# A change to a kernel

A Trainium2 kernel in raw Bass. Each change is traced through the code before it is run; then its result is given, and at the end why.

## The inputs

The reference program's inputs, by name, type and shape:

~~~text
x: float32 [16, 56, 512]
ctx_4096: float32 [16, 1500, 512]
L0_attn_norm_w: float32 [512]
L0_attn_in_proj_w: float32 [18560, 512]
L0_attn_conv_w: float32 [10240, 4]
L0_attn_conv_b: float32 [10240]
L0_attn_dt_bias: float32 [128]
L0_attn_A_log: float32 [128]
L0_attn_Dp: float32 [128]
L0_attn_gnorm_w: float32 [8192]
L0_attn_out_proj_w: float32 [512, 8192]
L0_ffn_W_base: float32 [512, 512]
L0_ffn_b_base: float32 [512]
L0_ffn_W_router: float32 [8, 512]
L0_ffn_lora_A: float32 [8, 16, 512]
L0_ffn_lora_B: float32 [8, 512, 16]
~~~

## The kernel

This version passes the check below. Parts that the changes do not touch are left out, as marked.

~~~python
import concourse.bass as bass
from concourse import mybir
from contextlib import ExitStack
f32 = mybir.dt.float32
f32r = mybir.dt.float32r
ALU = mybir.AluOpType
ACT = mybir.ActivationFunctionType
AX = mybir.AxisListType
P = 128
SEQS, LEN, DM = 16, 56, 512
TOK = SEQS * LEN
PAD = 64
PAIRS = SEQS // 2
HALF = TOK // 2
KT = DM // P
TT = TOK // P
GROUPS, HEADS, HD = 8, 128, 64
# ... lines 18 to 22 left out
KJ, KP = 12, 125
KR, KB = 3, 4
RING = 6
UNIT = KB * DM
SQ, NB = 32, 16
LOWEST = -3.0e38
EXP, RANK = 8, 16
# ... lines 30 to 32 left out
SUB = 32
# ... lines 34 to 38 left out
def layer_kernel(nc, A):
    ctx = ExitStack()
    with ctx:
# ... lines 42 to 45 left out
        def sem(name):
            return ctx.enter_context(nc.semaphore(name))
        acc = sb("acc", [P, TT, DM])
        ident = sb("ident", [P, P])
# ... lines 50 to 67 left out
        hid = sb("hid", [P, 2, SEQS * PAD], f32, mix)
# ... lines 69 to 73 left out
        cs_j = sb("cs_j", [P, PAIRS, HEADS], f32, mix)
        dt_j = sb("dt_j", [P, PAIRS, HEADS], f32, mix)
        conv_w = sb("conv_w", [P, CONVS, TAPS], f32, mix)
        yg = sb("yg", [P, 2, TOK], f32, mix)
        sq = sb("sq", [P, TOK], f32, mix)
        sqsum = sb("sqsum", [P, TOK], f32, mix)
# ... lines 80 to 82 left out
        causal = sb("causal", [P, LEN], f32, mix)
        causal_hi = sb("causal_hi", [P, LEN], f32, mix)
# ... lines 85 to 88 left out
        part = sb("part", [P, TT, DM], f32, mix)
# ... lines 90 to 99 left out
        own = sb("own", [P, SUB], f32, mix)
        picked = sb("picked", [P, TT, SUB], f32, mix)
        ssq = sb("ssq", [P, TT], f32, mix)
        spare = part[:].rearrange("p t d -> p (t d)")
        cs_all, dt_all = spare[:, 0:SEQS * PAD], spare[:, SEQS * PAD:2 * SEQS * PAD]
# ... lines 105 to 109 left out
        qT = sb("qT", [P, KT, 4, P], f32, att)
# ... lines 111 to 114 left out
        x2T = sb("x2T", [P, KT, P], f32, att)
        wbT = sb("wbT", [P, KT, DM], f32, att)
        waT = sb("waT", [P, KT, P + EXP], f32, att)
# ... lines 118 to 122 left out
        widths = dict(
            nmax=1, esum=1, rsum=1, mv2=2, var2=1, rstd2=1, mv3=2, var3=1, rstd3=1,
            lg=8, nlm=1, le=8, lsum=1, lr=1, pr=8, v1=1, k1=8, km1=1, oh1=8, p2=8, v2=1, k2=8, km2=1,
            sel=8, top=8, tsum=1, tr=1, wgt=8, st2=6, st3=6)
# ... lines 127 to 131 left out
        bank = pb("bank", [P, 8, 512])
        proj = [bank[:, 0:2, :], bank[:, 2:4, :]]
        yt = bank[:, 4:6, :]
        ob = bank[:, 6:8, :]
        scores = bank[:, 0:4, 0:KJ * SQ]
        turn = bank[:, 4, :]
        pv = bank[:, 5, :]
        ffn = bank[:, 6, :]
        misc = bank[:, 7, :]
        cs_dram = nc.dram_tensor("cs_scratch", (2, HEADS, PAIRS, LEN), f32).ap()
        names = """params_loaded dtw_loaded consts_set pool_step sqs_done ms0_set r0_set h_scaled
            hT_done h_evac_hi h_evac_lo dtw_hi dtw_lo dt_proj dt_act dt_dve cs_stored cst_done cst_evac
# ... lines 144 to 150 stand in the diff
            hw_done hw_tr hw_evac ffn_done ffn_read var3_done rstd3_done out_ready dstep""".split()
        s = {n: sem(n) for n in names}
        w_loaded = [sem(f"w_loaded{i}") for i in range(3)]
# ... lines 154 to 160 stand in the diff
            if isinstance(g, int):
                if per * g + k > 0:
                    eng.wait_ge(semaphore, per * g + k)
            else:
                eng.wait_ge(semaphore, g * per + k)
        def within(g, c):
            return not isinstance(g, int) or 0 <= g * CT + c < GROUPS * CT
        def has_group(g):
            return not isinstance(g, int) or g < GROUPS
        def w_exists(g, idx):
            return not isinstance(g, int) or g * WT + idx < GROUPS * WT
        def seqs(ap):
            return ap.rearrange("p (b i) -> p b i", b=SEQS)
        def bank_seqs(t):
            return t.rearrange("p h (b i) -> p (h b) i", i=PAD)[:, :, 0:LEN]
        def every_other(ap, b):
            return ap.rearrange("p (q b) i -> p b q i", b=2)[:, b]
        def real(ap):
            return ap.rearrange("p (b i) -> p b i", b=SEQS)[:, :, 0:LEN]
# ... lines 180 to 186 left out
        def x1_pieces(u):
            return sum(1 + ((2 * u + q) * LEN // P != ((2 * u + q + 1) * LEN - 1) // P) for q in range(2))
# ... lines 189 to 194 left out
        def over_groups(eng, body):
            for g in range(GROUPS):
                body(g)
# ... lines 198 to 205 stand in the diff
                             (conv_b[:], A["conv_b"]), (gnorm[:], A["gnorm"]),
                             (skip[0:HD, :], A["skip"][0:1, :].broadcast_to([HD, GROUPS * CT])),
                             (skip[HD:P, :], A["skip"][1:2, :].broadcast_to([HD, GROUPS * CT]))):
                sp.dma_start(dst, src).then_inc(s["params_loaded"], 16)
            def load_w(g, idx):
                if not w_exists(g, idx):
                    return
                wait(sp, s["w_low"], WT, g, idx - 2)
                sp.dma_start(w_raw[:, idx % 3, :], A["w_in"][g * WT + idx, :, :]
                             ).then_inc(w_loaded[idx % 3], 16)
            def load_wo(g, c):
                if not within(g, c):
                    return
                wait(sp, s["wo_low"], CT, g, c - 1)
                if isinstance(g, int) and g == 0 and c == 0:
                    sp.wait_ge(s["dtw_lo"], 1)
                sp.dma_start(wo_raw[:, c % 2, :], A["w_out"][g * CT + c, :, :]).then_inc(wo_loaded[c % 2], 16)
            def load_cs(g, c):
                if not within(g, c):
                    return
                wait(sp, s["m_done"], CT, g, c - 3)
                for half in range(2):
                    src = cs_dram[half, bass.ds(g * 16 + 2 * c, 2), :, :].rearrange("h p i -> (h p i)")
                    sp.dma_start(decay[PAD * half:PAD * half + LEN, c % 4, :],
                                 src.unsqueeze(0).broadcast_to([LEN, TOK])).then_inc(cs_loaded[c % 4], 16)
            for idx in range(2):
                load_w(0, idx)
# ... lines 233 to 239 stand in the diff
                             ).then_inc(s["cs_stored"], 16)
            sp.wait_ge(s["cs_stored"], 32)
            sp.wait_ge(s["zeroed"], 1)
            for c in range(3):
                load_cs(0, c)
            def group(g):
                for st in range(CT):
                    if st == 0 and not (isinstance(g, int) and g == 0):
# ... lines 248 to 253 left out
            over_groups(sp, group)
            rows = A["context"].rearrange("s p n -> (s p) n")
            def load_unit(unit):
                r, slot = unit % KR, slot_of(unit)
                for q in range(2):
                    first = (2 * (unit // KR) + q) * KP
                    spans = ((0, P),) if first + P <= SEQS * KP else ((0, 112), (112, KP))
                    for lo, hi in spans:
                        sp.dma_start(piece(unit)[lo:hi, q, :],
                                     rows[first + lo:first + hi, r * UNIT:(r + 1) * UNIT]
                                     ).then_inc(unit_loaded[slot], 16)
            sp.wait_ge(s["w_used"], GROUPS * WT)
            load_unit(0)
            load_unit(1)
            sp.wait_ge(s["cb_done"], GROUPS)
            load_unit(2)
            sp.wait_ge(s["outb_done"], GROUPS * TT)
            sp.wait_ge(s["sum_done"], GROUPS * TT)
            for unit in range(KR, RING):
                load_unit(unit)
            for dst, src in ((wbT[:], A["w_base"].rearrange("p (k n) -> p k n", k=KT)),
                             (waT[:], A["w_a"].rearrange("p (k n) -> p k n", k=KT)),
                             (wlb[:], A["w_b"]),
                             (bias[:], A["b_base"].broadcast_to([P, DM]))):
                sp.dma_start(dst, src).then_inc(s["ffn_loaded"], 16)
            for u in range(PAIRS):
                if 1 <= u < PAIRS - 1:
                    for r in range(KR):
                        sp.wait_ge(s["v_mm"], KR * (u - 1) + r + 1)
                        load_unit(KR * (u + 1) + r)
        @block.gpsimd
        def _(pool):
# ... lines 286 to 288 left out
            g_.memset(ident[:], 0.0).then_inc(s["pool_step"], 1)
            g_.memset(causal[:], 1.0)
            g_.memset(causal_hi[:], 1.0).then_inc(s["pool_step"], 1)
            pool.wait_ge(s["pool_step"], 2)
            g_.affine_select(out=ident[:], in_=ident[:], compare_op=ALU.not_equal, fill=1.0, base=0,
                             pattern=[[-1, P]], channel_multiplier=1)
            for mask, base in ((causal, 0), (causal_hi, PAD)):
                last = g_.affine_select(out=mask[:], in_=mask[:], compare_op=ALU.is_ge, fill=0.0, base=base,
                                        pattern=[[1, LEN]], channel_multiplier=-1)
            last.then_inc(s["consts_set"], 1)
# ... lines 299 to 302 left out
            g_.memset(cmat[:], 0.0).then_inc(s["zeroed"], 1)
            for i, (lo, hi) in enumerate(((0, 4), (4, TT))):
                pool.wait_ge(s["ms0_set"], i + 1)
                g_.tensor_tensor(r0[:, lo:hi], ms0[:, lo:hi], epsc[:, lo:hi], ALU.pow).then_inc(s["r0_set"], 1)
            def split_low(g, idx):
                if not w_exists(g, idx):
                    return
                wait(pool, s["w_high"], WT, g, idx + 1)
                wait(pool, s["w_used"], WT, g, idx - 2)
# ... lines 312 to 317 stand in the diff
            split_low(0, 0)
            split_low(0, 1)
            pool.wait_ge(s["residual_loaded"], 16)
            g_.tensor_tensor(acc[:], acc[:], acc[:], ALU.add).then_inc(s["residual_set"], 1)
            def y_low(g, c):
# ... lines 323 to 325 left out
                g_.tensor_tensor(y_lo[:, c % 4, :], yg[:, c % 2, :], y_hi[:, c % 4, :].bitcast(f32),
                                 ALU.subtract).then_inc(s["y_low"], 1)
            def add_squares(g, c):
# ... lines 329 to 331 left out
                g_.tensor_tensor(out=sqsum[:], in0=sq[:], in1=sqsum[:], op=ALU.add).then_inc(s["sqsum_done"], 1)
# ... lines 333 to 335 left out
            def group(g, steps=CT):
                for st in range(steps):
# ... lines 338 to 345 left out
                    if st == 1 and not (isinstance(g, int) and g == 0):
# ... lines 347 to 353 left out
            def load_x1(u):
                at_least(pool, s["z2_done"], u - 1)
                at_least(pool, s["q_tr"], u - 1)
                lo, hi = 2 * LEN * u, 2 * LEN * (u + 1)
                pool.wait_ge(s["x1_set"], (hi - 1) // P + 1)
                for q in range(2):
                    at, end = lo + LEN * q, lo + LEN * (q + 1)
                    row = PAD * q
# ... lines 362 to 366 left out
            def store(u):
                pool.wait_ge(s["out_ready"], u + 1)
                for q in range(2):
                    g_.dma_start(A["out"][(2 * u + q) * LEN:(2 * u + q + 1) * LEN, :],
                                 z3[PAD * q:PAD * q + LEN, u % 2, :]).then_inc(stored[u % 2], 16)
            pool.wait_ge(s["x1p_zero"], 1)
            for t in range(TT):
# ... lines 374 to 378 left out
                g_.tensor_tensor(shift1[:, t:t + 1], nmean1[:, t:t + 1], rstd1[:, t:t + 1],
                                 ALU.mult).then_inc(s["ln1_rstd"], 1)
# ... lines 381 to 397 left out
                pool.wait_ge(stored[i], 32 * PAIRS // 2)
        @block.scalar
# ... lines 400 to 406 stand in the diff
            act.wait_ge(s["params_loaded"], 16 * 8)
            act.wait_ge(s["dtw_loaded"], 16)
            a(wo_hi[:, 0, :], wo_raw[:, 0, :], ACT.Copy).then_inc(s["dtw_hi"], 1)
            def split_high(g, idx):
                if not w_exists(g, idx):
                    return
                wait(act, w_loaded[idx % 3], 16 * (WT // 3), g, 16 * (idx // 3 + 1))
                wait(act, s["w_used"], WT, g, idx - 2)
# ... lines 415 to 424 stand in the diff
            a(seqs(yg[:, 0, :]), bank_seqs(proj[1]), ACT.Identity,
              bias=dt_bias[:, 0:1]).then_inc(s["dt_act"], 1)
            act.wait_ge(s["dt_act"], 1)
            a(yg[:, 1, :], yg[:, 0, :], ACT.Abs).then_inc(s["dt_act"], 1)
            act.wait_ge(s["dt_act"], 2)
            a(yg[:, 1, :], yg[:, 1, :], ACT.Exp, scale=-1.0).then_inc(s["dt_act"], 1)
# ... lines 431 to 442 stand in the diff
                a(seqs(conv[:, m % 2, :]), bank_seqs(proj[idx % 2]), ACT.Identity, bias=conv_b[:, bass.ds(col, 1)],
                  scale=conv_w[:, bass.ds(col, 1), TAPS - 1]).then_inc(s["tap0_done"], 1)
            def silu(g, m, dst):
# ... lines 446 to 448 left out
                a(real(dst), seqs(conv[:, m % 2, :]), ACT.Silu).then_inc(s["silu_done"], 1)
            def silu_gate(g, c):
                wait(act, s["w_used"], WT, g, 4 + 2 * c)
                wait(act, s["p_done"], CT, g, c - 1)
                a(seqs(gate[:, c % 2, :]), bank_seqs(proj[1]), ACT.Silu).then_inc(s["gate_done"], 1)
# ... lines 454 to 458 left out
            def y_high(g, c):
# ... lines 460 to 463 left out
                a(y_hi[:, c % 4, :], yg[:, c % 2, :], ACT.Copy).then_inc(s["y_high"], 1)
            def squares(g, c):
                if not within(g, c):
                    return
                if c % CT == 0:
                    wait(act, s["ss_done"], 1, g, 0)
                    a(sqsum[:], yg[:, c % 2, :], ACT.Square).then_inc(s["sq_done"], 1)
                else:
                    wait(act, s["sqsum_done"], 7, g, c - 1 if c > 0 else c)
                    a(sq[:], yg[:, c % 2, :], ACT.Square).then_inc(s["sq_done"], 1)
            def wo_high(g, c):
# ... lines 475 to 478 left out
                a(wo_hi[:, c % 4, :], wo_raw[:, c % 2, :], ACT.Copy,
                  scale=gnorm[:, bass.ds(g * CT + c, 1)]).then_inc(s["wo_high"], 1)
            def distance(g, c):
                if not within(g, c):
                    return
                wait(act, s["d_done"], CT, g, c + 1)
                a(decay[:, c % 4, :], decay[:, c % 4, :], ACT.Abs).then_inc(s["abs_done"], 1)
            def exps(g, lo, hi):
                for c in range(lo, hi):
                    wait(act, s["abs_done"], CT, g, c + 1)
                    a(decay[:, c % 4, :], decay[:, c % 4, :], ACT.Exp, scale=-1.0).then_inc(s["exp_done"], 1)
            def group(g, steps=CT):
# ... lines 491 to 499 stand in the diff
                    if exp_step:
                        exps(g, st, st + 1)
                    if not live and st == 0:
                        wo_high(g, -2)
                        wo_high(g, -1)
                    squares(g, st - 2)
                    if live:
                        if st == 0:
                            first_tap(g, 0, g + GROUPS * CT, 0)
                            wo_high(g, -2)
# ... lines 510 to 514 left out
                            silu(g, 1, cmat[:])
                        else:
                            split_high(g, 4 + 2 * st)
# ... lines 518 to 524 stand in the diff
                        wait(act, s["yres_done"], CT, g, st - 1)
# ... lines 526 to 533 stand in the diff
                            for t in range(TT):
                                wait(act, s["outa_done"], TT, g, t + 1)
                                wait(act, s["sum_done"], TT, g, 0)
                                a(part[:, t, :], ob[:, t % 2, :], ACT.Copy).then_inc(s["outa_evac"], 1)
# ... lines 538 to 543 left out
            def queries(u, blocks):
# ... lines 545 to 550 left out
                src = turn.rearrange("p (k t) -> p k t", k=KT)
                for c in blocks:
                    for row in range(4):
                        last = a(qT[SQ * row:SQ * (row + 1), :, c, :], src[SQ * c:SQ * (c + 1)], ACT.Copy)
                if 3 in blocks:
                    last.then_inc(s["q_set"], 1)
# ... lines 557 to 559 left out
            def x2_evac(u):
                act.wait_ge(s["x2_tr"], u + 1)
                a(x2T[:], misc.rearrange("p (k t) -> p k t", k=KT), ACT.Copy).then_inc(s["x2_evac"], 1)
# ... lines 563 to 568 left out
            def probs_evac(u, r):
                act.wait_ge(s["pT_tr"], KR * u + r + 1)
                at_least(act, s["v_mm"], KR * (u - 1) + r + 1)
                a(probsT[:, KB * r:KB * (r + 1), :], bank[:, r, :].rearrange("p (j t) -> p j t", j=KB),
                  ACT.Copy).then_inc(s["pT_evac12"], 1)
# ... lines 574 to 588 left out
                    queries(u + 1, (2, 3))
            x2_evac(PAIRS - 1)
            router_exp(PAIRS - 1)
# ... lines 592 to 597 stand in the diff
                                ALU.add).then_inc(s["ms0_set"], 1)
                dve.wait_ge(s["r0_set"], i + 1)
# ... lines 600 to 619 stand in the diff
            dve.wait_ge(s["dt_dve"], 2)
            v.scalar_tensor_tensor(out=real(dt_all), in0=seqs(yg[:, 0, :]), scalar=0.0,
                                   in1=seqs(yg[:, 1, :]), op0=ALU.max, op1=ALU.add).then_inc(s["dt_dve"], 1)
# ... lines 623 to 632 stand in the diff
                    if sh == 1:
                        wait(dve, s["tap0_done"], 10, g, m + 1)
                    else:
                        wait(dve, s["conv_tap"], 30, g, 3 * m + sh - 1)
                    v.scalar_tensor_tensor(out=dst[:, :, sh:LEN], in0=src[:, :, 0:LEN - sh],
                                           scalar=conv_w[:, bass.ds(col, 1), TAPS - 1 - sh],
                                           in1=dst[:, :, sh:LEN], op0=ALU.mult,
                                           op1=ALU.add).then_inc(s["conv_tap"], 1)
            def add_skip(g, c):
# ... lines 642 to 646 left out
                for b in range(2):
                    last = v.scalar_tensor_tensor(out=every_other(seqs(yg[:, c % 2, :]), b),
                                                  in0=every_other(real(hid[:, c % 2, :]), b),
                                                  scalar=skip[:, bass.ds(g * CT + c, 1)],
                                                  in1=yt[:, b, :].rearrange("p (q i) -> p q i", i=PAD)[:, :, 0:LEN],
                                                  op0=ALU.mult, op1=ALU.add)
                last.then_inc(s["yres_done"], 1)
            def multiply_gate(g, c):
# ... lines 655 to 658 left out
                v.tensor_tensor(yg[:, c % 2, :], yg[:, c % 2, :], gate[:, c % 2, :],
                                ALU.mult).then_inc(s["p_done"], 1)
            def wo_low(g, c):
                if not within(g, c):
                    return
                wait(dve, s["wo_high"], CT, g, c + 1)
                v.scalar_tensor_tensor(out=wo_lo[:, c % 4, :], in0=wo_raw[:, c % 2, :],
                                       scalar=gnorm[:, bass.ds(g * CT + c, 1)],
                                       in1=wo_hi[:, c % 4, :].bitcast(f32), op0=ALU.mult,
                                       op1=ALU.subtract).then_inc(s["wo_low"], 1)
            def scale_hid(g, c):
                if not within(g, c):
# ... lines 671 to 676 stand in the diff
                        bc(dt_j[:, 4 * r:4 * r + 4, bass.ds(g * 16 + 2 * c, 2)], 3, HD),
                        ALU.mult).then_inc(s["hd_done"], 1)
            def differences(g, c):
                if not within(g, c):
                    return
                wait(dve, cs_loaded[c % 4], 64, g, 32 * (c // 4 + 1))
                t = decay[:, c % 4, :].rearrange("p (h q i) -> p h q i", h=2, i=LEN)
                v.tensor_tensor(t, t, bc(cs_j[:, :, bass.ds(g * 16 + 2 * c, 2)].rearrange("p q h -> p h q"), 3, LEN),
                                ALU.subtract).then_inc(s["d_done"], 1)
            def weigh(g, c):
                if not within(g, c):
                    return
                wait(dve, s["exp_done"], CT, g, c + 1)
                wait(dve, s["y_done"], CT, g, c)
                wait(dve, s["cbm_done"], 1, g, 1 if c >= 0 else 0)
                v.scalar_tensor_tensor(
                    out=mixw[:], in0=decay[:, c % 4, :].rearrange("p (h q i) -> p h q i", h=2, i=LEN), scalar=1.0,
                    in1=bc(cbm[:], 1, 2), op0=ALU.mult, op1=ALU.mult).then_inc(s["m_done"], 1)
            def mask_cb(g):
                wait(dve, s["m_done"], CT, g, 0)
                wait(dve, s["cb_done"], 1, g, 1)
                v.tensor_tensor(cbm[:], ob[:, 0, 0:PAIRS * LEN].rearrange("p (q i) -> p q i", i=LEN),
                                bc(causal[:], 1, PAIRS), ALU.mult).then_inc(s["cbm_done"], 1)
            def group_squares(g):
                wait(dve, s["ss_done"], 1, g, 0)
                v.tensor_tensor(picked[:], ob[:, 0, 0:TT * SUB].rearrange("p (t a) -> p t a", a=SUB),
                                bc(own[:], 1, TT), ALU.mult).then_inc(s["ss_picked"], 1)
                wait(dve, s["ss_picked"], 1, g, 0)
                v.tensor_reduce(ssq[:], picked[:], AX.X, ALU.add).then_inc(s["ss_summed"], 1)
                wait(dve, s["ss_summed"], 1, g, 0)
                v.tensor_scalar(ms[:], ssq[:], 1.0 / (CT * P), RMS_EPS, ALU.mult, ALU.add).then_inc(s["ms_done"], 1)
            def add_output(g, t):
                wait(dve, s["outb_done"], TT, g, t - TT + 1)
                if t == 0:
                    if isinstance(g, int) and g == 1:
# ... lines 712 to 714 left out
                v.tensor_tensor(part[:, t, :], ob[:, (t + 1) % 2, :], part[:, t, :],
                                ALU.add).then_inc(s["psum_added"], 1)
                wait(dve, s["psum_added"], TT, g, t - TT + 1)
                v.scalar_tensor_tensor(out=acc[:, t, :], in0=part[:, t, :], scalar=rg[:, t:t + 1],
                                       in1=acc[:, t, :], op0=ALU.mult, op1=ALU.add).then_inc(s["sum_done"], 1)
            def keys_part(u, r, half):
                wait_unit(dve, KR * u + r)
                at_least(dve, s["s_mm"], 2 * (u - 1) + half + 1)
                for q in range(2):
                    v.transpose(
# ... lines 725 to 734 stand in the diff
                dve.wait_ge(s["ln1_step"], 2 * t + 1)
                v.bn_aggr(mv1[:, t, :], stats[:]).then_inc(s["ln1_step"], 1)
                dve.wait_ge(s["ln1_step"], 2 * t + 2)
                v.tensor_scalar(var1[:, t:t + 1], mv1[:, t, 1:2], LN_EPS, None, ALU.add).then_inc(s["ln1_var"], 1)
                v.tensor_scalar(nmean1[:, t:t + 1], mv1[:, t, 0:1], -1.0, None, ALU.mult).then_inc(s["ln1_var"], 1)
            def group(g, steps=CT):
                live = has_group(g)
                first = isinstance(g, int) and g == 0
                for st in range(steps):
# ... lines 744 to 750 stand in the diff
                        if st == 0:
                            wo_low(g, -2)
                            wo_low(g, -1)
# ... lines 754 to 768 stand in the diff
                        dve.wait_ge(s["p_done"], GROUPS * CT)
                        keys_part(0, 0, 0)
                        keys_part(0, 0, 1)
                    if st == 1 and not first:
                        group_squares(g)
                        for t in range(TT):
# ... lines 775 to 781 stand in the diff
            for r in range(1, KR):
                for half in range(2):
                    keys_part(0, r, half)
            steps = [1]
            def link(ins):
                ins.then_inc(s["dstep"], 1)
                steps[0] += 1
                dve.wait_ge(s["dstep"], steps[0])
            def score_max(u):
                dve.wait_ge(s["s_mm"], 2 * (u + 1))
                at_least(dve, s["exps_done"], u)
                v.tensor_reduce(S["nmax"], scores, AX.XY, ALU.max, negate=True).then_inc(s["nmax_done"], 1)
            def probs_evac(u):
                dve.wait_ge(s["pT_tr"], KR * u + 1)
                at_least(dve, s["v_mm"], KR * (u - 1) + 1)
                v.tensor_copy(probsT[:, 0:KB, :], bank[:, 0, :].rearrange("p (j t) -> p j t", j=KB)
                              ).then_inc(s["pT_evac0"], 1)
            def norm2_sum(u):
# ... lines 800 to 803 left out
                v.scalar_tensor_tensor(out=x2[:, u % 2, :], in0=pv, scalar=S["rsum"], in1=x1p[:, u % 2, :],
                                       op0=ALU.mult, op1=ALU.add).then_inc(s["z2_done"], 1)
            def norm2_stats(u):
# ... lines 807 to 809 left out
                v.tensor_scalar(S["var2"], S["mv2"][:, 1:2], LN_EPS, None, ALU.add).then_inc(s["var2_done"], 1)
            def norm2_apply(u):
                dve.wait_ge(s["rstd2_done"], u + 1)
                v.tensor_scalar(x2[:, u % 2, :], x2[:, u % 2, :], S["mv2"][:, 0:1], S["rstd2"], ALU.subtract,
                                ALU.mult).then_inc(s["x2_done"], 1)
            def route_logits(u):
                dve.wait_ge(s["route_done"], u + 1)
                link(v.tensor_copy(S["lg"], misc[:, P:P + EXP]))
                v.tensor_reduce(S["nlm"], S["lg"], AX.X, ALU.max, negate=True).then_inc(s["lg_done"], 1)
            def route(u):
                dve.wait_ge(s["le_done"], u + 1)
                link(v.reciprocal(S["lr"], S["lsum"]))
                link(v.tensor_scalar(S["pr"], S["le"], S["lr"], None, ALU.mult))
                link(v.tensor_reduce(S["v1"], S["pr"], AX.X, ALU.max))
                link(v.scalar_tensor_tensor(out=S["k1"], in0=S["pr"], scalar=S["v1"], in1=order[:],
                                            op0=ALU.is_equal, op1=ALU.mult))
                link(v.tensor_reduce(S["km1"], S["k1"], AX.X, ALU.max))
                link(v.tensor_scalar(S["oh1"], order[:], S["km1"], None, ALU.is_equal))
                link(v.scalar_tensor_tensor(out=S["p2"], in0=S["oh1"], scalar=-4.0, in1=S["pr"], op0=ALU.mult,
                                            op1=ALU.add))
                link(v.tensor_reduce(S["v2"], S["p2"], AX.X, ALU.max))
# ... lines 831 to 840 left out
                v.tensor_tensor(hw.rearrange("p (e r) -> p e r", r=RANK),
                                misc[:, 0:P].rearrange("p (e r) -> p e r", r=RANK), bc(S["wgt"], 2, RANK),
                                ALU.mult).then_inc(s["hw_done"], 1)
# ... lines 844 to 846 left out
            def norm3_sum(u):
# ... lines 848 to 851 left out
                ins = v.tensor_tensor(z3[:, u % 2, :], ffn, x2[:, u % 2, :], ALU.add)
                ins.then_inc(s["ffn_read"], 1)
                dve.wait_ge(s["ffn_read"], u + 1)
                link(v.tensor_tensor(z3[:, u % 2, :], z3[:, u % 2, :], bias[:], ALU.add))
            def norm3_stats(u):
                link(v.bn_stats(S["st3"], z3[:, u % 2, :]))
                link(v.bn_aggr(S["mv3"], S["st3"]))
                v.tensor_scalar(S["var3"], S["mv3"][:, 1:2], LN_EPS, None, ALU.add).then_inc(s["var3_done"], 1)
            def norm3_apply(u):
                dve.wait_ge(s["rstd3_done"], u + 1)
                v.tensor_scalar(z3[:, u % 2, :], z3[:, u % 2, :], S["mv3"][:, 0:1], S["rstd3"], ALU.subtract,
                                ALU.mult).then_inc(s["out_ready"], 1)
# ... lines 864 to 898 left out
            norm3_apply(PAIRS - 1)
        @block.tensor
# ... lines 901 to 908 stand in the diff
                        pe.wait_ge(s["h_scaled"], t + 1)
                        last = tr([proj[0], proj[1], yt, ob][i // 2][:, i % 2, q * P:(q + 1) * P],
                                  part[:, t, k * P:(k + 1) * P], ident[:])
                    last.then_inc(s["hT_done"], 1)
# ... lines 913 to 919 stand in the diff
                            last = mm(place, w[:, k * P:(k + 1) * P],
                                      x[:, k, half * HALF:(half + 1) * HALF],
                                      start=(k == 0 and i == 0), stop=(k == KT - 1 and i == 2))
# ... lines 923 to 936 stand in the diff
            def transpose_hid(g, c):
                if not within(g, c):
# ... lines 939 to 941 left out
                for r in range(2):
                    for q in range(4):
                        pair = 4 * r + q
                        last = tr(yt[:, r, q * P:(q + 1) * P], hid[:, c % 2, pair * P:(pair + 1) * P], ident[:])
                    last.then_inc(s["t_done"], 1)
            def y_product(g, c):
# ... lines 948 to 951 left out
                for pair in range(PAIRS):
                    for b in range(2):
                        own_rows = slice(PAD * b, PAD * (b + 1))
                        for h in range(2):
                            last = mm(yt[HD * h:HD * (h + 1), b, pair * PAD:pair * PAD + LEN],
                                      hd_dt[own_rows, pair, HD * h:HD * (h + 1)], mixw[own_rows, h, pair, :],
                                      start=True, stop=True)
                last.then_inc(s["y_done"], 1)
# ... lines 960 to 967 stand in the diff
                last.then_inc(s["cb_done"], 1)
            def out_product(t, b, g, done):
                for c in range(4):
                    if t == 0 and c in (0, 3):
                        wait(pe, s["y_low"], CT, g, done - (c == 0))
                        wait(pe, s["wo_low"], CT, g, done - (c == 0))
                    tok = slice(t * P, (t + 1) * P)
                    for i, (y, w) in enumerate(((y_hi, wo_hi), (y_hi, wo_lo), (y_lo, wo_hi))):
                        last = mm(ob[:, b, :], y[:, c, tok], w[:, c, :], start=(c == 0 and i == 0),
                                  stop=(c == 3 and i == 2))
                return last
            def sum_squares(g):
                wait(pe, s["sqsum_done"], 7, g, 0)
                if has_group(g):
                    wait(pe, s["cbm_done"], 1, g, 1)
                for i in range(P // SUB):
                    last = mm(ob[SUB * i:SUB * (i + 1), 0, 0:TT * SUB].rearrange("p (t a) -> p t a", a=SUB),
                              ones[:], sqsum[:].rearrange("p (t i a) -> p i t a", t=TT, a=SUB)[:, i],
                              start=True, stop=True)
                last.then_inc(s["ss_done"], 1)
            def turn_queries(u):
# ... lines 989 to 992 left out
                for k in range(KT):
                    last = tr(turn[:, k * P:(k + 1) * P], x1p[:, u % 2, k * P:(k + 1) * P], ident[:])
                last.then_inc(s["q_tr"], 1)
            def second_half(g):
# ... lines 997 to 999 left out
                for t in range(TT):
                    if t == 1:
                        wait(pe, s["ss_picked"], 1, g, 0)
                    elif t > 1:
# ... lines 1004 to 1009 left out
            def first_half(g):
                wait(pe, s["psum_added"], TT, g, 0)
                wait(pe, s["cbm_done"], 1, g, 1)
# ... lines 1013 to 1016 left out
            def group(g, steps=CT):
                live = has_group(g)
                for st in range(steps):
                    if live and st == 0:
                        wait(pe, s["conv_tap"], 30, g, 0)
                        project(g, 0)
                        wait(pe, s["gate_done"], CT, g, 0)
# ... lines 1024 to 1036 stand in the diff
                        if st:
                            wait(pe, s["gate_done"], CT, g, st)
                        else:
                            wait(pe, s["conv_tap"], 30, g, 6)
# ... lines 1041 to 1046 stand in the diff
                    if live and st == 5:
                        first_half(g)
            over_groups(pe, group)
            group(GROUPS, 2)
            def score(u):
# ... lines 1052 to 1059 left out
                for b in range(NB):
                    if b == 0:
                        pe.wait_ge(s["kT_set"], 12 * u + 10)
                    elif b == NB // 2:
                        pe.wait_ge(s["kT_set"], 12 * u + 12)
                    for row in range(4):
                        lo, n = SQ * row, min(SQ, KP - SQ * row)
                        for q in range(2):
                            last = mm(scores[PAD * q:PAD * (q + 1), row, :].rearrange("p (j i) -> p j i", i=SQ)[:, :, 0:n],
                                      qT[lo:lo + SQ, b // 4, b % 4, PAD * q:PAD * (q + 1)],
                                      keysT[lo:lo + SQ, q, b, :, 0:n], start=(b == 0), stop=(b == NB - 1))
                    if b % 8 == 7:
                        last.then_inc(s["s_mm"], 1)
            def turn_x2(u):
# ... lines 1074 to 1077 left out
                for k in range(KT):
                    last = tr(misc[:, k * P:(k + 1) * P], x2[:, u % 2, k * P:(k + 1) * P], ident[:])
                last.then_inc(s["x2_tr"], 1)
            def feed_forward(u):
# ... lines 1082 to 1084 left out
                for k in range(KT):
                    last = mm(misc[:, 0:P + EXP], x2T[:, k, :], waT[:, k, :], start=(k == 0), stop=(k == KT - 1))
                last.then_inc(s["route_done"], 1)
                at_least(pe, s["ffn_read"], u)
                for k in range(KT):
                    last = mm(ffn, x2T[:, k, :], wbT[:, k, :], start=(k == 0), stop=False)
                last.then_inc(s["base_done"], 1)
            def turn_hw(u):
                pe.wait_ge(s["hw_done"], u + 1)
                tr(misc[:, 0:P], hw, ident[:]).then_inc(s["hw_tr"], 1)
# ... lines 1095 to 1097 left out
            def turn_probs(u, r):
                if r == 0:
                    pe.wait_ge(s["exps_done"], u + 1)
                for j in range(KB):
                    last = tr(bank[:, r, j * P:(j + 1) * P], probs[:, KB * r + j, :], ident[:])
                last.then_inc(s["pT_tr"], 1)
            def values(u, r):
# ... lines 1105 to 1110 left out
                for j in range(KB):
                    for q in range(2):
                        last = mm(pv[PAD * q:PAD * (q + 1), :], probsT[0:KP, KB * r + j, PAD * q:PAD * (q + 1)],
                                  piece(KR * u + r)[0:KP, q, j * DM:(j + 1) * DM],
                                  start=(r + j == 0), stop=(r == KR - 1 and j == KB - 1))
                last.then_inc(s["v_mm"], 1)
# ... lines 1117 to 1137 left out
def layouts(inputs):
# ... lines 1139 to 1144 left out
    gate, hid = tiles[:64], tiles[64:128]
# ... lines 1146 to 1189 left out
~~~

## The check

Each version is built for the chip and then run in the instruction-level simulator with its race detector on. The run must end, and the outputs must be finite and agree with the reference within bounds. A version can fail by a data race, a semaphore race, a deadlock, NaN or inf, wrong values, a read of memory that it has not written, or a refusal by the build. The simulator fills memory that was never written with NaN and refuses most reads of bytes that still belong to an earlier tile.

## Change 1, to the kernel above

~~~diff
--- before.py
+++ after.py
@@ -144,7 +144,7 @@
             w_high w_low w_used tap0_done conv_tap silu_done gate_done t_done hd_done y_done yres_done
             p_done y_high y_low sq_done sqsum_done d_done abs_done exp_done m_done cb_done cbm_done
             ss_done ss_picked ss_summed ms_done rg_done outa_done outa_evac outb_done psum_added sum_done
-            wo_high wo_low zeroed
+            wo_high wo_low zeroed cs_all_set
             residual_loaded residual_set ln1_step ln1_pool ln1_var ln1_rstd x1_set ffn_loaded x1p_zero
             q_tr q_set lowest_set kT_set s_mm v_mm nmax_done exps_done pT_tr pT_evac0 pT_evac12
             base_done z2_done var2_done rstd2_done x2_done x2_tr x2_evac route_done lg_done le_done
@@ -154,7 +154,7 @@
         wo_loaded = [sem(f"wo_loaded{i}") for i in range(2)]
         cs_loaded = [sem(f"cs_loaded{i}") for i in range(4)]
         unit_loaded = [sem(f"unit_loaded{i}") for i in range(RING)]
-        x_loaded = [sem(f"x_loaded{i}") for i in range(2)]
+        x_loaded = [sem(f"x_loaded{i}") for i in range(3)]
         x1_loaded = [sem(f"x1_loaded{i}") for i in range(2)]
         stored = [sem(f"stored{i}") for i in range(2)]
         def wait(eng, semaphore, per, g, k):
@@ -198,8 +198,8 @@
         @block.sync
         def _(sp):
             x = A["x"].rearrange("(t p) d -> p t d", p=P)
-            sp.dma_start(part[:, 0:4, :], x[:, 0:4, :]).then_inc(x_loaded[0], 16)
-            sp.dma_start(part[:, 4:TT, :], x[:, 4:TT, :]).then_inc(x_loaded[1], 16)
+            for i, (lo, hi) in enumerate(((0, 2), (2, 4), (4, TT))):
+                sp.dma_start(part[:, lo:hi, :], x[:, lo:hi, :]).then_inc(x_loaded[i], 16)
             sp.dma_start(wo_raw[:, 0, :], A["w_dt"]).then_inc(s["dtw_loaded"], 16)
             for dst, src in ((norm_w[:], A["norm_w"]), (dt_bias[:], A["dt_bias"]), (a_log[:], A["a_log"]),
                              (conv_w[:], A["conv_w"].rearrange("p (t k) -> p t k", k=TAPS)),
@@ -233,7 +233,7 @@
             sp.dma_start(acc[:], x).then_inc(s["residual_loaded"], 16)
             for idx in range(2, 6):
                 load_w(0, idx)
-            sp.wait_ge(s["dt_dve"], 6)
+            sp.wait_ge(s["cs_all_set"], 1)
             for half in range(2):
                 sp.dma_start(cs_dram[half].rearrange("h p i -> h p i"),
                              cs_all.rearrange("h (p two i) -> h p two i", two=2, i=PAD)[:, :, half, 0:LEN]
@@ -312,6 +312,7 @@
                 slot = idx % 3
                 g_.tensor_tensor(w_lo[:, slot, :], w_raw[:, slot, :], w_hi[:, slot, :].bitcast(f32),
                                  ALU.subtract).then_inc(s["w_low"], 1)
+            pool.wait_ge(s["h_scaled"], TT)
             pool.wait_ge(s["dtw_hi"], 1)
             g_.tensor_tensor(wo_lo[:, 0, :], wo_raw[:, 0, :], wo_hi[:, 0, :].bitcast(f32),
                              ALU.subtract).then_inc(s["dtw_lo"], 1)
@@ -400,7 +401,7 @@
         def _(act):
             a = nc.scalar.activation
             for t in range(TT):
-                act.wait_ge(x_loaded[t // 4], 16)
+                act.wait_ge(x_loaded[min(t // 2, 2)], 16)
                 if t:
                     act.wait_ge(s["sqs_done"], t)
                 a(sq[:, 0:DM], part[:, t, :], ACT.Square, accum_out=ssq0[:, t:t + 1]).then_inc(s["sqs_done"], 1)
@@ -415,10 +416,10 @@
                 a(w_hi[:, idx % 3, :], w_raw[:, idx % 3, :], ACT.Copy).then_inc(s["w_high"], 1)
             split_high(0, 0)
             split_high(0, 1)
-            for k in range(KT):
-                for r, n in ((0, 4), (1, 3)):
+            for r, n in ((0, 4), (1, 3)):
+                for k in range(KT):
                     i = 2 * k + r
-                    act.wait_ge(s["hT_done"], i + 1)
+                    act.wait_ge(s["hT_done"], KT * r + k + 1)
                     a(h_hi[:, k, r * 512:r * 512 + n * P], [proj[0], proj[1], yt, ob][i // 2][:, i % 2, 0:n * P],
                       ACT.Copy, scale=norm_w[:, k:k + 1]).then_inc(s["h_evac_hi"], 1)
             act.wait_ge(s["dt_proj"], 1)
@@ -431,12 +432,11 @@
             a(a_exp[:], a_log[:], ACT.Exp).then_inc(s["dt_act"], 1)
             act.wait_ge(s["dt_act"], 4)
             a(yg[:, 1, :], yg[:, 1, :], ACT.Ln, bias=1.0).then_inc(s["dt_act"], 1)
-            def dt_token_major():
-                for i in range(4):
-                    act.wait_ge(s["cst_done"], i + 1)
-                    dst = (cs_j if i < 2 else dt_j)[:, 4 * (i % 2):4 * (i % 2) + 4, :]
-                    a(dst, [yt, ob][i // 2][:, i % 2, :].rearrange("p (q h) -> p q h", q=4),
-                      ACT.Copy).then_inc(s["cst_evac"], 1)
+            def dt_token_major(i):
+                act.wait_ge(s["cst_done"], i + 1)
+                dst = (cs_j if i < 2 else dt_j)[:, 4 * (i % 2):4 * (i % 2) + 4, :]
+                a(dst, bank[:, (4, 5, 7, 6)[i], :].rearrange("p (q h) -> p q h", q=4),
+                  ACT.Copy).then_inc(s["cst_evac"], 1)
             def first_tap(g, idx, col, m):
                 wait(act, s["w_used"], WT, g, idx + 1)
                 wait(act, s["silu_done"], 10, g, m - 1)
@@ -491,9 +491,9 @@
                 live = has_group(g)
                 first = isinstance(g, int) and g == 0
                 for st in range(steps):
-                    if not (first and st == 0):
+                    if not (first and st < 3):
                         distance(g, st + 2)
-                    exp_step = live and st % 4 == 1
+                    exp_step = live and st % 4 == 1 and not (first and st == 1)
                     if exp_step:
                         exps(g, st - 1, st)
                     y_high(g, st - 2)
@@ -518,7 +518,11 @@
                             wo_high(g, st - 2)
                         first_tap(g, 2 + 2 * st, g * CT + st, 2 + st)
                         if first and st == 0:
-                            dt_token_major()
+                            act.wait_ge(s["dt_dve"], 5)
+                            a(real(cs_all), seqs(sq[:]), ACT.Copy).then_inc(s["cs_all_set"], 1)
+                        if first and st == 1:
+                            dt_token_major(3)
+                            exps(0, 0, 1)
                         if exp_step:
                             exps(g, st + 1, st + 3)
                         split_high(g, 5 + 2 * st)
@@ -526,8 +530,17 @@
                         silu(g, 2 + st, hid[:, st % 2, :])
                         silu_gate(g, st)
                         if first and st == 0:
-                            for c in range(3):
-                                distance(0, c)
+                            for i in range(3):
+                                dt_token_major(i)
+                            distance(0, 0)
+                        if first and st == 1:
+                            distance(0, 1)
+                            distance(0, 2)
+                            exps(0, 1, 3)
+                        if first and st == 2:
+                            distance(0, 3)
+                            distance(0, 4)
+                            exps(0, 3, 4)
                         if st == 5:
                             if first:
                                 act.wait_ge(s["cs_stored"], 32)
@@ -592,6 +605,15 @@
         @block.vector
         def _(dve):
             v = nc.vector
+            v.memset(hid[:].rearrange("p a n -> p (a n)"), 0.0)
+            keep = sqsum[:]
+            v.memset(keep, 1.0).then_inc(s["dt_dve"], 1)
+            dve.wait_ge(s["dt_dve"], 1)
+            v.memset(keep.rearrange("p (b i) -> p b i", i=LEN)[:, :, 0:1], 0.0)
+            dve.wait_ge(s["zeroed"], 1)
+            v.tensor_reduce(own[:], ident[:].rearrange("p (i a) -> p a i", a=SUB), AX.X, ALU.add)
+            v.tensor_copy(causal[PAD:P, :], causal_hi[PAD:P, :]).then_inc(s["dstep"], 1)
+            dve.wait_ge(s["dstep"], 1)
             for i, (lo, hi) in enumerate(((0, 4), (4, TT))):
                 dve.wait_ge(s["sqs_done"], hi)
                 v.tensor_scalar(ms0[:, lo:hi], ssq0[:, lo:hi], 1.0 / DM, RMS_EPS, ALU.mult,
@@ -600,20 +622,15 @@
                 for t in range(lo, hi):
                     v.tensor_scalar(part[:, t, :], part[:, t, :], r0[:, t:t + 1], None,
                                     ALU.mult).then_inc(s["h_scaled"], 1)
-            v.memset(hid[:].rearrange("p a n -> p (a n)"), 0.0)
-            for k in range(KT):
-                for r, n in ((0, 4), (1, 3)):
+            for r, n in ((0, 4), (1, 3)):
+                for k in range(KT):
                     i = 2 * k + r
-                    dve.wait_ge(s["h_evac_hi"], i + 1)
+                    dve.wait_ge(s["h_evac_hi"], KT * r + k + 1)
                     v.scalar_tensor_tensor(out=h_lo[:, k, r * 512:r * 512 + n * P],
                                            in0=[proj[0], proj[1], yt, ob][i // 2][:, i % 2, 0:n * P],
                                            scalar=norm_w[:, k:k + 1],
                                            in1=h_hi[:, k, r * 512:r * 512 + n * P].bitcast(f32),
                                            op0=ALU.mult, op1=ALU.subtract).then_inc(s["h_evac_lo"], 1)
-            keep = sqsum[:]
-            v.memset(keep, 1.0).then_inc(s["dt_dve"], 1)
-            dve.wait_ge(s["dt_dve"], 1)
-            v.memset(keep.rearrange("p (b i) -> p b i", i=LEN)[:, :, 0:1], 0.0)
             dve.wait_ge(s["hT_done"], 8)
             v.memset(spare[:, 0:2 * SEQS * PAD], 0.0).then_inc(s["dt_dve"], 1)
             dve.wait_ge(s["dt_act"], 5)
@@ -623,10 +640,9 @@
             dve.wait_ge(s["dt_dve"], 3)
             v.tensor_scalar(seqs(yg[:, 0, :]), real(dt_all), a_exp[:, 0:1], -1.0, ALU.mult,
                             ALU.mult).then_inc(s["dt_dve"], 1)
-            dve.wait_ge(s["dt_dve"], 4)
-            v.tensor_tensor_scan(sq[:], keep, yg[:, 0, :], 0.0, ALU.mult, ALU.add).then_inc(s["dt_dve"], 1)
-            dve.wait_ge(s["dt_dve"], 5)
-            v.tensor_copy(real(cs_all), seqs(sq[:])).then_inc(s["dt_dve"], 1)
+            def running_sum():
+                dve.wait_ge(s["dt_dve"], 4)
+                v.tensor_tensor_scan(sq[:], keep, yg[:, 0, :], 0.0, ALU.mult, ALU.add).then_inc(s["dt_dve"], 1)
             def taps(g, idx, col, m):
                 dst, src = seqs(conv[:, m % 2, :]), bank_seqs(proj[idx % 2])
                 for sh in range(1, TAPS):
@@ -671,6 +687,8 @@
                     return
                 for r in range(2):
                     wait(dve, s["t_done"], 2 * CT, g, 2 * c + r + 1)
+                    if g + c == 0:
+                        dve.wait_ge(s["cst_evac"], r + 3)
                     v.tensor_tensor(
                         hd_dt[:, 4 * r:4 * r + 4, :].rearrange("p q (h d) -> p q h d", h=2),
                         yt[:, r, :].rearrange("p (q h d) -> p q h d", q=4, h=2),
@@ -725,10 +743,6 @@
                         keysT[:, q, 8 * half:8 * half + 8, KB * r:KB * (r + 1), :].rearrange("p b j i -> p j b i"),
                         piece(KR * u + r)[:, q, :].rearrange("p (j h b i) -> p h j b i", j=KB, h=2, i=SQ)[:, half]
                     ).then_inc(s["kT_set"], 1)
-            dve.wait_ge(s["zeroed"], 1)
-            v.tensor_reduce(own[:], ident[:].rearrange("p (i a) -> p a i", a=SUB), AX.X, ALU.add)
-            v.tensor_copy(causal[PAD:P, :], causal_hi[PAD:P, :]).then_inc(s["dstep"], 1)
-            dve.wait_ge(s["dstep"], 1)
             def norm1_stats(t):
                 dve.wait_ge(s["sum_done"], (GROUPS - 1) * TT + t + 1)
                 v.bn_stats(stats[:], acc[:, t, :]).then_inc(s["ln1_step"], 1)
@@ -744,7 +758,8 @@
                     add_skip(g, st - 2)
                     if live:
                         multiply_gate(g, st - 2)
-                    weigh(g, st - 1)
+                    if not (first and st == 1):
+                        weigh(g, st - 1)
                     if not live:
                         scale_hid(g, st - 1)
                         multiply_gate(g, st - 2)
@@ -754,15 +769,25 @@
                     if live and st == 0:
                         taps(g, 0, g + GROUPS * CT, 0)
                         taps(g, 1, g + GROUPS * CT + GROUPS, 1)
+                        if first:
+                            running_sum()
                     if live:
                         scale_hid(g, st - 1)
                         taps(g, 2 + 2 * st, g * CT + st, 2 + st)
                         wo_low(g, st - 2)
                     if first and st == 0:
-                        dve.wait_ge(s["cst_evac"], 4)
-                        for c in range(3):
-                            differences(0, c)
-                    differences(g, st + 3)
+                        mask_cb(0)
+                        dve.wait_ge(s["cst_evac"], 2)
+                        differences(0, 0)
+                    elif first and st == 1:
+                        weigh(0, 0)
+                        differences(0, 1)
+                        differences(0, 2)
+                    else:
+                        if first and st == 2:
+                            differences(0, 3)
+                            differences(0, 4)
+                        differences(g, st + 3)
                     if not live and st == 1:
                         v.memset(bank[:, 3, 0:KJ * SQ].rearrange("p (j i) -> p j i", i=SQ)[:, :, KP - 3 * SQ:SQ],
                                  LOWEST).then_inc(s["lowest_set"], 1)
@@ -775,7 +800,7 @@
                             add_output(g, t)
                             if not live:
                                 norm1_stats(t)
-                    if live and st == 0:
+                    if live and st == 0 and not first:
                         mask_cb(g)
             over_groups(dve, group)
             group(GROUPS, 2)
@@ -901,8 +926,8 @@
         def _(pe):
             mm, tr = nc.tensor.matmul, nc.tensor.transpose
             pe.wait_ge(s["consts_set"], 1)
-            for k in range(KT):
-                for r, n in ((0, 4), (1, 3)):
+            for r, n in ((0, 4), (1, 3)):
+                for k in range(KT):
                     i = 2 * k + r
                     for q in range(n):
                         t = 4 * r + q
@@ -913,7 +938,7 @@
             def product(out, hi, lo, as_scaled=False):
                 for k in range(KT):
                     if as_scaled:
-                        pe.wait_ge(s["h_evac_lo"], max(2 * k + 2, 4))
+                        pe.wait_ge(s["h_evac_lo"], max(KT + k + 1, KT + 2))
                     for i, (w, x) in enumerate(((hi, h_hi), (hi, h_lo), (lo, h_hi))):
                         for half in range(2):
                             place = out[:, half, :].rearrange("p (b i) -> p b i", i=PAD)[:, :, 0:LEN]
@@ -923,14 +948,15 @@
                 return last
             pe.wait_ge(s["dtw_lo"], 1)
             product(proj[1], wo_hi[:, 0, :], wo_lo[:, 0, :], as_scaled=True).then_inc(s["dt_proj"], 1)
-            def dt_token_major():
-                pe.wait_ge(s["dt_dve"], 6)
-                for i in range(4):
-                    for q in range(4):
-                        pair = 4 * (i % 2) + q
-                        last = tr([yt, ob][i // 2][:, i % 2, q * P:(q + 1) * P],
-                                  (cs_all, dt_all)[i // 2][:, pair * P:(pair + 1) * P], ident[:])
-                    last.then_inc(s["cst_done"], 1)
+            def dt_token_major(i):
+                pe.wait_ge(s["cs_all_set"], 1)
+                if i == 3:
+                    pe.wait_ge(s["cbm_done"], 1)
+                for q in range(4):
+                    pair = 4 * (i % 2) + q
+                    last = tr(bank[:, (4, 5, 7, 6)[i], q * P:(q + 1) * P],
+                              (cs_all, dt_all)[i // 2][:, pair * P:(pair + 1) * P], ident[:])
+                last.then_inc(s["cst_done"], 1)
             def project(g, idx):
                 wait(pe, s["w_low"], WT, g, idx + 1)
                 product(proj[idx % 2], w_hi[:, idx % 3, :], w_lo[:, idx % 3, :]).then_inc(s["w_used"], 1)
@@ -960,8 +986,6 @@
             def cb_product(g):
                 wait(pe, s["silu_done"], 10, g, 2)
                 wait(pe, s["outa_evac"], TT, g, 0)
-                if isinstance(g, int) and g == 0:
-                    pe.wait_ge(s["cst_evac"], 4)
                 for b in range(SEQS):
                     last = mm(ob[PAD * (b % 2):PAD * (b % 2 + 1), 0, b // 2 * LEN:(b // 2 + 1) * LEN],
                               bmat[:, b * PAD:(b + 1) * PAD], cmat[:, b * PAD:b * PAD + LEN], start=True, stop=True)
@@ -1024,13 +1048,14 @@
                         if isinstance(g, int) and g == 0:
                             pe.wait_ge(s["dt_act"], 1)
                         project(g, 1)
-                        if isinstance(g, int) and g == 0:
-                            dt_token_major()
                     if st == 0:
                         transpose_hid(g, -1)
                     if live:
                         wait(pe, s["conv_tap"], 30, g, 3 * st + 6 if st else 3)
                         project(g, 2 + 2 * st)
+                    if g == 0 and st == 1:
+                        dt_token_major(3)
+                        pe.wait_ge(s["cst_evac"], 2)
                     if st:
                         transpose_hid(g, st - 1)
                     if live:
@@ -1041,6 +1066,9 @@
                         project(g, 3 + 2 * st)
                     if live and st == 0:
                         cb_product(g)
+                        if g == 0:
+                            for i in range(3):
+                                dt_token_major(i)
                     y_product(g, st - 1)
                     if st == 1 and not (isinstance(g, int) and g == 0):
                         second_half(g)
~~~

### Trace

1. The hunks, in order.
 - New semaphore `cs_all_set`; `x_loaded` grows to three; the load of `part` is cut as (0,2),(2,4),(4,7).
 - SP's cs store waits on `cs_all_set` in place of `dt_dve` 6.
 - Pool adds `h_scaled >= TT` before `dtw_lo`.
 - ACT: index of `x_loaded`; h evacuation r-outer; `dt_token_major(i)` one bank at a time, banks (4,5,7,6); cs copy moved to ACT; distances and exps of group 0 regrouped.
 - DVE: memsets of `hid` and `keep`, `own` and `causal` moved to the front; evacuation r-outer; `running_sum` inside group 0; `scale_hid` waits on `cst_evac`; `mask_cb(0)`, `weigh(0,0)` and differences reordered.
 - PE: transposes r-outer; threshold `max(KT + k + 1, KT + 2)`; `cst_evac` wait dropped from `cb_product`; token-major transposes moved.

2. `x_loaded[min(t // 2, 2)]`: t=0,1 gives 0; t=2,3 gives 1; t=4,5,6 gives 2, matching the three pieces. One DMA per semaphore, awaited at 16, the full count that the Trainium skill's DMA page requires.

3. Pool's new wait: does it close a cycle? DVE raises `h_scaled` after `r0_set`, which Pool issues earlier; DVE's front now waits `zeroed`, also earlier on Pool and before Pool's `ms0_set` wait. Lines 299–302 are left out; nothing printed makes them depend on DVE. No cycle.

4. Moved DVE prologue. `own` reads `ident` and `causal` is patched after `zeroed`, which Pool raises after `consts_set`. `dstep` is still raised once, so `steps = [1]` holds. `keep` is `sqsum`; its first other writer is `squares(0,0)` on ACT at st 2, after ACT has waited `dt_dve` 5, the scan. `dt_dve` counts: 1 keep, 2 spare, 3 dt_all, 4 yg, 5 scan; no printed wait asks for 6 any longer.

5. r-outer order. PE, ACT and DVE now count KT*r+k+1 alike; i = 2k+r is the bank, visited 0,2,4,6,1,3,5,7. DVE reads a bank after ACT's count for it, so they do not share it. `product` into banks 2,3 waits 6 at k=0: that covers count 2 (bank 2) and count 6 (bank 3). For k=1,2,3 the waits are 6,7,8, each covering h_lo[k] in both halves. The last wait of 8 covers banks 0–7 before any later PE write. `hT_done` 8 still precedes the memset of `spare`, after all reads of `part`.

6. cs copy on ACT: `act.wait_ge(s["dt_dve"], 5)` covers the memset and the scan. `real(cs_all)` and `seqs(sq[:])` are both [128,16,56]. Could ACT and DVE wait for each other? DVE reaches `running_sum` after taps of m=0,1, which need first taps that ACT issued earlier. DVE's taps for m=2 need `first_tap(0, 2, ..)`, also issued by ACT before its wait. No cycle. SP and PE both wait `cs_all_set`, which carries dt_all's writes with it. Reuse of `part` at st 5 follows `cs_stored` 32 on ACT, which itself waited `cst_done` 4.

7. PSUM banks. Should `cb_product` still wait for `cst_evac`? It writes bank 6, drained in step 5, and the token-major transposes no longer precede it there. After it, transposes 0,1,2 go to 4,5,7. Transpose 3 goes to bank 6 behind `cbm_done >= 1`, the end of DVE's read of the cb product. `transpose_hid(0,0)` rewrites 4,5 behind `cst_evac` 2, and ACT evacuates in order 0,1,2,3. Banks 6,7 are next written by `first_half(0)`; by then y is built from hd_dt, whose `scale_hid(0,0)` waited `cst_evac` 4. The start of `y_product` is left out, yet it consumes hd_dt.

8. `scale_hid`: r=0 waits 3, i=2 filling dt_j[0:4]; r=1 waits 4, i=3 filling dt_j[4:8]. The test `g + c == 0` is also true for g=1, c=-1, where 4 has long been reached; that extra wait is harmless.

9. Deadlock at st 0. ACT: silu 2 (conv_tap 9), gate 0 (w_used 4), evacuations 0–2, distance 0 (d_done 1). DVE: `mask_cb(0)` needs `cb_done`, which needs silu_done 2 and project 3; then `cst_evac` 2, then `cs_loaded[0]` 32, from SP after `cs_all_set`. PE: project 3, cb, transposes. All advance.

10. Deadlock at st 1. DVE's `scale_hid(0,0)` waits `t_done` 1,2 and `cst_evac` 4. PE: project 4 (conv_tap 9), transpose 3 (`cbm_done`), `cst_evac` 2, transpose_hid. ACT: split 6, first_tap m=3, evacuation 3, `exps(0,0,1)` with abs_done 1. Then DVE does taps m=3, `weigh(0,0)` on exp_done 1, and differences 1,2. ACT's silu 3 needs conv_tap 12, then distances 1,2 and exps 1,2. PE's `y_product(0,0)` comes last and nothing before it needs it.

11. Does split 6, now ahead of exp 0, wait on SP behind `load_cs(0,4)`, which needs m_done 1? SP's step body is left out. Weights 0–5 and cs 0–2 are already loaded before it; no printed line puts weight 6 after cs 4.

12. st 2. DVE: `weigh(0,1)` on exp_done 2, then differences 3,4,5. Load 4 waits m_done 1 and load 5 waits m_done 2, both raised by then. ACT at the end: distances 3,4 (d_done 5) and exp 3. At st 3, `distance(0,5)`; `weigh(0,2)` and `weigh(0,3)` need exp_done 3 and 4, present. At st 5, exps 4, 5, then 6 and 7. Each c is subtracted, made absolute and exponentiated once, in order. Slot 0 is refilled only after weigh 0, so no decay value is lost.

13. Differences read cs_j after `cst_evac` 2, its two halves; `mask_cb(0)` runs once, since the later call has `not first`.

14. Forecast: no fault found. The riskiest new access is transpose 3 into bank 6, shared with the cb product; `pe.wait_ge(s["cbm_done"], 1)` closes it, with `cst_evac` 4 in `scale_hid` on the reading side. What remains uncertain is the left-out order of SP's loads.

Verdict before the run: it passes the check (chance of passing: 86 in 100).

### Result

The version passed the check. It also gave the right result on a Trainium2 chip.

## Why change 1 passed

A near version deadlocked:

~~~text
DeadlockException: Deadlock detected!
simulate(): machine quiescent with 20 timeline(s) still parked — deadlock:
  core 0 I-107: parked on SemWait { wait: SyncWait { sync_type: semaphore, id: 120, ant_name: Some("w_low"), wait_mode: sem_ge_imm, wait_value: Some(9), wait_reg: None }, receive_overhead_ns: 0 }
  core 0 I-1714: parked on SemWait { wait: SyncWait { sync_type: semaphore, id: 135, ant_name: Some("d_done"), wait_mode: sem_ge_imm, wait_value: Some(5), wait_reg: None }, receive_overhead_ns: 8 }
[cut]
~~~

From that version to this one:

~~~diff
--- before.py
+++ after.py
@@ -492,9 +492,6 @@
                 first = isinstance(g, int) and g == 0
                 for st in range(steps):
-                    if not (first and st < 2):
+                    if not (first and st < 3):
                         distance(g, st + 2)
-                    if first and st == 2:
-                        distance(0, 3)
-                        exps(0, 3, 4)
                     exp_step = live and st % 4 == 1 and not (first and st == 1)
                     if exp_step:
@@ -541,4 +538,8 @@
                             distance(0, 2)
                             exps(0, 1, 3)
+                        if first and st == 2:
+                            distance(0, 3)
+                            distance(0, 4)
+                            exps(0, 3, 4)
                         if st == 5:
                             if first:
~~~

The most fragile point is ACT at step 2 of group 0, where distances 3 and 4 must not come before the first tap of m=4. DVE issues `differences(0, 3)` and `differences(0, 4)` only after `taps(g, 2 + 2 * st, ...)`, which waits for `tap0_done` 5. ACT raises that with `first_tap` later in its own step 2.

The near version had `if not (first and st < 2)`, so ACT opened step 2 with `distance(0, 4)`, waiting for `d_done` 5. Only 3 had been raised (differences 0 to 2). DVE would then be held in taps for m=4: a cycle. The message's `d_done` wait of 5 matches this ACT wait: among the printed lines only `distance` waits on `d_done`, and 5 is its value for c = 4 of group 0. The `w_low` wait of 9 follows: it needs `split_high` of index 8, which ACT issues at step 2 behind the stuck distance. Its waiter is likely SP's `load_w` of index 11, since PE's `project` of index 8 stands behind a wait for `conv_tap` 15, which needs the held taps of m=4; the message names no engine.

This version skips steps 0 to 2 with `st < 3` and places `distance(0, 3)`, `distance(0, 4)` and `exps(0, 3, 4)` after `silu_gate`, behind that first tap. The rule comes from the code: a wait on an in-order queue must not stand ahead of an instruction its own signal depends on. The passing run and the chip run confirm the result.

The trace in hindsight. The forecast was right. Step 12 came closest: it placed distances 3 and 4 at the end of ACT's step 2 with `d_done` 5, but did not ask what an earlier wait would do against taps of m=4, the cycle of the near version. Steps 9 and 10 made that kind of test for steps 0 and 1.

Step 3 rested on left-out Pool lines, step 6 on the left-out first tap of m=1, steps 9 and 10 on the left-out waits of `silu`, step 7 on the start of `y_product`, and step 11 on SP's left-out step body. The pass settles the doubt in step 11 about SP's load order, and that in step 7 about reuse of banks 6 and 7, for this version.

To carry over. When a software pipeline's first steps are regrouped across engines, check for each moved wait whether the engine that signals it must first pass an instruction the waiting engine issues later in the same step.
